# A change to a kernel

A Trainium2 kernel in Tile for eight cores. Each change is traced through the code before it is run; then its result is given, and at the end why.

## The inputs

From the reference program:

~~~python
kernel_name = 'mk_seq_preln_d1_jaxref_r8_70b0e6'
~~~

The reference program's inputs, by name, type and shape, before any split over the cores:

~~~text
L0_attn_x: bfloat16 [1, 1024, 256]
L0_attn_Wq: bfloat16 [256, 256]
L0_attn_bq: bfloat16 [256]
L0_attn_Wk: bfloat16 [256, 256]
L0_attn_bk: bfloat16 [256]
L0_attn_Wv: bfloat16 [256, 256]
L0_attn_bv: bfloat16 [256]
L0_attn_Wo: bfloat16 [256, 256]
L0_attn_bo: bfloat16 [256]
L0_ffn_gate_w: bfloat16 [256, 768]
L0_ffn_up_w: bfloat16 [256, 768]
L0_ffn_down_w: bfloat16 [768, 256]
L0_ffn_gate_scale: bfloat16 [768]
L0_ffn_up_scale: bfloat16 [768]
L0_ffn_down_scale: bfloat16 [256]
~~~

## The kernel

This version passes the check below.

~~~python
import numpy as np
import ml_dtypes
from contextlib import ExitStack
import concourse.bass as bass
from concourse import mybir
BF = mybir.dt.bfloat16
F32 = mybir.dt.float32
I16 = mybir.dt.int16
ALU = mybir.AluOpType
ACTF = mybir.ActivationFunctionType
NORM2_MAX = 240.0 ** 2
G8 = [list(range(8))]
ALL8 = ("core_a", "core_b", "hbm")
NH, E, FI = 16, 256, 768
def input_shard_spec():
    return {"L0_attn_x": (None, ALL8, None)}
def _const_tables():
    hm = np.zeros((128, 8, 128), np.float32)
    for p in range(128):
        hm[p, p // 16] = 1.0
    d = np.arange(128) % 16
    theta = np.power(10000.0, -(d // 2 * 2).astype(np.float64) / 16.0).astype(np.float32)
    sign = np.where(d % 2 == 0, -1.0, 1.0)
    slot = np.arange(128)
    per = []
    for r in range(8):
        mask = (slot[:, None] <= 8 * np.arange(16)[None, :] + r).astype(np.float64)
        ang = ((128 * r + slot)[None, :].astype(np.float32) * theta[:, None]).astype(np.float64)
        per.append(np.concatenate([np.cos(ang), np.sin(ang) * sign[:, None], mask], axis=1))
    b = lambda a: a.astype(ml_dtypes.bfloat16)
    cen = (np.eye(256) - 1.0 / 256).reshape(2, 128, 256).transpose(1, 0, 2).reshape(128, 512)
    shm = np.where(np.arange(1031)[None, :] - 7 <= 8 * slot[:, None], 0.0, -1e30)
    return b(shm), b(np.concatenate([hm.reshape(128, 1024), cen], axis=1)), b(np.concatenate(per, axis=0))
def kernel(tc, ins, outs):
    nc = tc.nc
    out = outs[0]
    shm_np, hm_np, tab_np = _const_tables()
    shm_d = nc.inline_tensor(shm_np, name="shifted_mask")
    hm_d = nc.inline_tensor(hm_np, name="head_tab")
    tab_d = nc.inline_tensor(tab_np, name="core_tab")
    V, S, P, G, SP = nc.vector, nc.scalar, nc.tensor, nc.gpsimd, nc.sync
    with ExitStack() as st:
        sb = st.enter_context(tc.sbuf_pool(name="sb", bufs=1))
        ps = st.enter_context(tc.psum_pool(name="ps", bufs=1))
        T = lambda shape, dt, name: sb.tile(shape, dt, name=name)
        B = lambda bank, shape, dt, name, off=0: ps.tile(shape, dt, name=name, offset=2048 * bank + off)
        st.enter_context(tc.manual_schedule())
        x_sb = T([128, E], BF, "x_sb"); xq_sb = T([128, E], BF, "xq_sb")
        tab = T([128, 272], BF, "tab"); ident = T([128, 128], BF, "ident"); hmc = T([128, 1536], BF, "hmc")
        hmx = hmc[:, 0:1024].rearrange("p (h q) -> p h q", h=8)
        cen = hmc[:, 1024:1536].rearrange("p (t e) -> p t e", t=2)
        wk = T([128, 2, E], BF, "wk"); wq = T([128, 2, E], BF, "wq")
        wv = T([128, 2, E], BF, "wv"); wo = T([128, 2, E], BF, "wo")
        brow = T([128, 3, E], BF, "brow"); brs = T([128, 2, E], BF, "brs"); borow = T([1, E], BF, "borow"); dsrow = T([1, E], BF, "dsrow"); gsrow = T([1, 2, 128], BF, "gsrow")
        fw = T([128, 768], BF, "fw")
        wt = lambda n: ins[n][:, :].rearrange("(t p) e -> p t e", p=128)
        row = lambda n: ins[n][:].rearrange("(o f) -> o f", o=1)
        V.memset(brow[:], 0.0)
        SP.dma_start(out=x_sb[:], in_=ins["L0_attn_x"][0])
        S.dma_start(out=wq[:], in_=wt("L0_attn_Wq"))
        S.dma_start(out=wk[:], in_=wt("L0_attn_Wk"))
        for i, b in enumerate(("bq", "bk", "bv")):
            G.dma_start(out=brow[0:1, i, :], in_=row("L0_attn_" + b))
        pid = SP.partition_id()
        S.dma_start(out=wv[:], in_=wt("L0_attn_Wv"))
        SP.dma_start(out=tab[:], in_=tab_d[bass.ds(pid * 128, 128), :])
        SP.dma_start(out=hmc[:], in_=hm_d[:, :])
        ti = SP.snap(pid * 3 // 4)
        SP.dma_start(out=fw[:, 0:256].rearrange("p (k c) -> p k c", k=2), in_=wt("L0_ffn_gate_w").rearrange("p k (t c) -> t p k c", t=6)[bass.ds(ti, 1)].rearrange("o p k c -> (o p) k c"))
        SP.dma_start(out=fw[:, 256:512].rearrange("p (k c) -> p k c", k=2), in_=wt("L0_ffn_up_w").rearrange("p k (t c) -> t p k c", t=6)[bass.ds(ti, 1)].rearrange("o p k c -> (o p) k c"))
        SP.dma_start(out=fw[:, 512:768], in_=ins["L0_ffn_down_w"][bass.ds(ti * 128, 128), :])
        SP.dma_start(out=wo[:], in_=wt("L0_attn_Wo"))
        SP.dma_start(out=gsrow[:, 0, :], in_=row("L0_ffn_gate_scale")[:, bass.ds(ti * 128, 128)])
        SP.dma_start(out=gsrow[:, 1, :], in_=row("L0_ffn_up_scale")[:, bass.ds(ti * 128, 128)])
        SP.dma_start(out=dsrow[:], in_=row("L0_ffn_down_scale"))
        SP.dma_start(out=borow[:], in_=row("L0_attn_bo"))
        mask = tab[:, 256:272]
        negm = T([128, 1024], BF, "negm")
        SP.dma_start(out=negm[:], in_=shm_d[:, bass.ds(7 - pid, 1024)])
        dz = T([128, 512], BF, "dz"); V.memset(dz[:], 0.0)
        mhalf = T([128, 1], F32, "mhalf"); V.memset(mhalf[:], -0.5)
        dum = T([128, 1], F32, "dum")
        S.activation(dum[:], mhalf[:], ACTF.Exp)
        onef = T([128, 128], BF, "onef"); V.memset(onef[:], 1.0)
        ones = onef[0:1, :]
        G.affine_select(out=ident[:], in_=onef[:], compare_op=ALU.is_equal, fill=0.0, base=0, pattern=[[-1, 128]], channel_multiplier=1)
        vp = T([128, NH, 17], BF, "vp")
        V.memset(vp[:, :, 16:17], 1.0)
        Pt = [T([128, 8, 128], BF, "P%d" % R) for R in range(8)]
        V.memset(Pt[4][:, :, 0:64], 0.0)
        V.memset(brs[:], 0.0)
        for R in (1, 2):
            V.memset(Pt[R][:, :, 0:16 * R], 0.0)
        dmy = B(7, [128, 512], F32, "dmy")
        def spin(n, w=512, d=None):
            for _ in range(n):
                P.matmul((d or dmy)[:, 0:w], lhsT=dz[:, 0:128], rhs=dz[:, 0:w], start=True, stop=True)
        def ln_stats(src, nm):
            stt = T([128, 6], F32, nm + "s"); mv = T([128, 2], F32, nm + "mv")
            ve = T([128, 1], F32, nm + "ve"); rs = T([128, 1], F32, nm + "rs")
            V.bn_stats(stt[:], src)
            V.bn_aggr(mv[:], stt[:])
            V.tensor_scalar(ve[:], mv[:, 1:2], 1e-5, None, ALU.add)
            G.tensor_tensor(rs[:], ve[:], mhalf[:], ALU.pow)
            return mv, rs
        def ln_apply(dst, src, st_):
            V.tensor_scalar(dst, src, st_[0][:, 0:1], st_[1][:], ALU.subtract, ALU.mult)
        swp = lambda ap: ap.rearrange("p (i s) -> p i s", s=2)[:, :, ::-1]
        def w_transpose(p, w, t):
            for k in range(2):
                P.transpose(p[:, k, :], w[:, t, k * 128:(k + 1) * 128], ident[:])
        def bias_mm(p, bi, half):
            for s in range(2):
                P.matmul(p[:, s, :], lhsT=(brs if s else brow)[:, bi, half * 128:half * 128 + 128], rhs=onef[:], start=(s == 0), stop=False, skip_group_check=True)
        def proj(p, wT, half):
            for s in range(2):
                for k in range(2):
                    P.matmul(p[:, s, :], lhsT=wT[half][s][:, k, :], rhs=xnT[:, k, :], start=False, stop=(k == 1), skip_group_check=True)
        kg = [T([128, 8, 128], BF, "kg%d" % i) for i in range(2)]
        qg = [T([128, 128], BF, "qg%d" % i) for i in range(2)]
        vg = T([128, 8, NH * 17], BF, "vg")
        wgl = T([128, 8, 768], BF, "wgl")
        ng = T([128, 8, 32], BF, "ng")
        ccm = tc.collective(replica_groups=G8, shared_outs=[xq_sb[:], kg[0][:], qg[0][:], qg[1][:], kg[1][:], vg[:], ng[:], wgl[:]], sems=8)
        cc = ccm.__enter__()
        sems = cc.sems
        waits = []
        def bcast(dst, src, **kw):
            i = len(waits)
            waits.append((sems[i], cc.remote_dma_broadcast_einops(dst, src, remote_sem=sems[i], **kw), dst))
        def acquire(*ids):
            for i in ids:
                cc.wait_inc(waits[i][0], waits[i][1], acquire=[waits[i][2]])
        wTs = {n: [[T([128, 2, 128], BF, "%sT%d%d" % (n, t, s)) for s in range(2)] for t in range(2)] for n in ("wq", "wk")}
        def evac_half(n, t, p):
            S.copy(wTs[n][t][0][:], p[:])
            S.copy(wTs[n][t][1][:].rearrange("p k (i s) -> p k i s", s=2), p[:].rearrange("p k (i s) -> p k i s", s=2)[:, :, :, ::-1])
        spin(5)
        stk = ln_stats(x_sb[:], "lnk")
        xn = T([128, E], BF, "xn"); xnT = T([128, 2, 128], BF, "xnT")
        ln_apply(xn[:], x_sb[:], stk)
        V.tensor_copy(brs[0:1].rearrange("p k (i s) -> p (k i) s", s=2), swp(brow[0:1, 0:2, :].rearrange("p k f -> p (k f)")))
        pwT = [B(i, [128, 2, 128], BF, "pw%d" % i) for i in range(4)]
        wl = (("wq", 0, wq), ("wk", 0, wk), ("wq", 1, wq), ("wk", 1, wk))
        def w_prep(i):
            n, t, w = wl[i]
            w_transpose(pwT[i], w, t)
            evac_half(n, t, pwT[i])
        w_prep(0)
        spin(1, 256)
        w_prep(1)
        w_prep(2)
        pq = [B(4, [128, 2, 128], F32, "pq0"), B(0, [128, 2, 128], F32, "pq1")]
        pk = [B(5, [128, 2, 128], F32, "pk0"), B(1, [128, 2, 128], F32, "pk1")]
        xp = B(6, [128, 2, 128], BF, "xp")
        for k in range(2):
            P.transpose(xp[:, k, :], xn[:, k * 128:(k + 1) * 128], ident[:])
        V.tensor_copy(xnT[:], xp[:])
        bcast(xq_sb[:], x_sb[:], rearrange="R (c S) f -> S (R c) f", sizes={"c": 16, "S": 8})
        for R in (3, 5):
            V.memset(Pt[R][:, :, 0:16 * R], 0.0)
        for R in (7, 6):
            G.memset(Pt[R][:, :, 0:16 * R], 0.0)
        w_prep(3)
        bias_mm(pq[0], 0, 0)
        bias_mm(pk[0], 1, 0)
        kT = [T([128, 128], BF, "kT%d" % i) for i in range(2)]
        qs = [T([128, 8, 16], BF, "qs%d" % i) for i in range(2)]
        t_ = {}
        def rmul(p, nm):
            t_[nm] = T([128, 2, 128], BF, "r" + nm)
            V.tensor_tensor(t_[nm][:], p[:], tab[:, 0:256].rearrange("p (s q) -> p s q", s=2), ALU.mult)
        def radd(dst, nm):
            r = (lambda ap: ap.rearrange("p (c s) -> p c s", s=8)) if nm[0] == "q" else (lambda ap: ap)
            V.tensor_tensor(dst, r(t_[nm][:, 0, :]), r(t_[nm][:, 1, :]), ALU.add)
        A2A = dict(rearrange="R p (S c) -> S p (R c)", sizes={"S": 8, "c": 16})
        qbd = [[T([128, 4, 128], BF, "qbd%d%d" % (i, g)) for g in range(2)] for i in range(2)]
        def expand(half):
            for hg in range(2):
                V.tensor_tensor(qbd[half][hg][:], qg[half][:].unsqueeze(1).broadcast_to([128, 4, 128]), hmx[:, 4 * hg:4 * hg + 4, :], ALU.mult)
        proj(pq[0], wTs["wq"], 0)
        rmul(pq[0], "q0")
        proj(pk[0], wTs["wk"], 0)
        rmul(pk[0], "k0")
        radd(qs[0][:].rearrange("p s c -> p c s"), "q0")
        radd(kT[0][:], "k0")
        bcast(qg[0][:], qs[0][:].rearrange("p s c -> p (s c)"), **A2A)
        bcast(kg[0][:], kT[0][:], repeat="R p f -> S p R f")
        wvT = T([128, 2, E], BF, "wvT"); woT = T([128, 2, E], BF, "woT"); woc = T([128, 2, E], BF, "woc")
        pwv = B(6, [128, 2, 2, 128], BF, "pwv")
        for t in range(2):
            w_transpose(pwv[:, t], wv, t)
        S.copy(wvT[:].rearrange("p k (t f) -> p t k f", t=2), pwv[:])
        bias_mm(pq[1], 0, 1)
        bias_mm(pk[1], 1, 1)
        proj(pq[1], wTs["wq"], 1)
        rmul(pq[1], "q1")
        proj(pk[1], wTs["wk"], 1)
        rmul(pk[1], "k1")
        pv = B(3, [128, E], F32, "pv")
        P.matmul(pv[:], lhsT=onef[:], rhs=brow[:, 2, :], start=True, stop=False)
        for k in range(2):
            P.matmul(pv[:], lhsT=xnT[:, k, :], rhs=wvT[:, k, :], start=False, stop=(k == 1))
        S.copy(vp[:, :, 0:16], pv[:].rearrange("p (h d) -> p h d", d=16))
        bcast(vg[:], vp[:].rearrange("p h d -> p (h d)"), repeat="R p f -> S p R f")
        acquire(1, 2)
        expand(0)
        radd(qs[1][:].rearrange("p s c -> p c s"), "q1")
        radd(kT[1][:], "k1")
        bcast(qg[1][:], qs[1][:].rearrange("p s c -> p (s c)"), **A2A)
        bcast(kg[1][:], kT[1][:], repeat="R p f -> S p R f")
        nrm = T([128, 32], BF, "nrm"); sq = [T([128, 128], BF, "sq%d" % i) for i in range(4)]
        for i, v in enumerate((kT[0][:], kT[1][:], qs[0][:].rearrange("p s c -> p (s c)"), qs[1][:].rearrange("p s c -> p (s c)"))):
            G.tensor_tensor(sq[i][:], v, v, ALU.mult)
        pwo = B(0, [128, 2, 2, 128], BF, "pwo"); pwc = B(1, [128, 2, E], F32, "pwc")
        for t in range(2):
            w_transpose(pwo[:, t], wo, t)
        for k in range(2):
            for t in range(2):
                P.matmul(pwc[:, k, :], lhsT=wo[:, t, k * 128:(k + 1) * 128], rhs=cen[:, t, :], start=(t == 0), stop=(t == 1))
        S.copy(woT[:].rearrange("p k (t f) -> p t k f", t=2), pwo[:])
        S.copy(woc[:], pwc[:])
        pgs = B(5, [128, 385], F32, "pgs")
        scl = T([128, 384], BF, "scl"); usb = T([128, 1], F32, "usb")
        P.matmul(pgs[:, 0:128], lhsT=ones, rhs=gsrow[:, 0, :], start=True, stop=True)
        P.matmul(pgs[:, 128:384], lhsT=ones, rhs=dsrow[:], start=True, stop=True)
        P.matmul(pgs[:, 384:385], lhsT=gsrow[:, 1, :], rhs=ones[:, 0:1], start=True, stop=True)
        V.tensor_copy(scl[:], pgs[:, 0:384])
        V.tensor_copy(usb[:], pgs[:, 384:385])
        acquire(0)
        px = B(7, [128, E], F32, "px")
        sx = T([128, 6], F32, "sx"); mx = T([128, 2], F32, "mx"); xbc = T([128, E], BF, "xbc")
        def x_bo(p):
            P.matmul(p, lhsT=ones, rhs=borow[:], start=True, stop=False)
            P.matmul(p, lhsT=ident[:], rhs=xq_sb[:], start=False, stop=True)
        x_bo(px[:])
        po = [B(6, [128, 8, 17], F32, "po0"), None]
        def po_zero(half):
            P.matmul(po[half][:].rearrange("p h d -> p (h d)"), lhsT=dz[:, 0:128], rhs=dz[:, 0:136], start=True, stop=True)
        fe = T([128, 768], BF, "fe"); fq = T([128, 768], BF, "fq")
        f2 = lambda t: t[:, 0:256].rearrange("p (k c) -> p k c", k=2)
        round_ops = [
            lambda: V.tensor_scalar(fe[:].bitcast(I16), fw[:].bitcast(I16), 0x7F80, None, ALU.bitwise_and),
            lambda: V.tensor_scalar(fe[:], fe[:], 2.0 ** -6, 24.0, ALU.max, ALU.mult),
            lambda: V.tensor_tensor(fw[:], fw[:], fe[:], ALU.add),
            lambda: (G.tensor_tensor(fw[:, 0:256], fw[:, 0:256], fe[:, 0:256], ALU.subtract),
                     G.tensor_tensor(fw[:, 512:768], fw[:, 512:768], fe[:, 512:768], ALU.subtract),
                     G.tensor_tensor(fq[:, 256:512], fw[:, 256:512], fe[:, 256:512], ALU.subtract)),
            lambda: V.tensor_tensor(f2(fq), f2(fw), scl[:, 0:128].unsqueeze(1).broadcast_to([128, 2, 128]), ALU.mult),
            lambda: V.scalar_tensor_tensor(fq[:, 512:768], fw[:, 512:768], usb[:], scl[:, 128:384], ALU.mult, ALU.mult),
        ]
        chunks = [(0, c) for c in ((4,), (0,), (1, 7), (2, 6), (3, 5))] + [(1, c) for c in ((0,), (1, 7), (2, 6), (3, 5), (4,))]
        SLB = (4, 2, 0)
        sviews = {}
        def smm(c):
            half, Rs = chunks[c]
            one = Rs == (4,)
            Sp = B(SLB[c % 3], [128, 2, 256 if one else 512], F32, "S%d" % c)
            off = 0
            views = []
            for R in Rs:
                w = 128 - 16 * R
                for hg in range(2):
                    P.matmul(Sp[:, hg, off:off + 4 * w].rearrange("p (h q) -> p h q", h=4), lhsT=kg[half][:, R, :],
                             rhs=qbd[half][hg][:, :, 16 * R:], start=True, stop=True)
                views.append((R, Sp[:, :, off:off + 4 * w].rearrange("p g (h q) -> p g h q", h=4)))
                off += 4 * w
            sviews[c] = views
        def exps(c):
            for R, v in sviews[c]:
                S.activation(Pt[R][:, :, 16 * R:].rearrange("p (g h) q -> p g h q", g=2), v, ACTF.Exp, scale=0.25)
        def masks(c):
            for R, v in sviews[c]:
                dg = Pt[R][:, :, 16 * R:16 * R + 16]
                V.tensor_tensor(dg, dg, mask.unsqueeze(1).broadcast_to([128, 8, 16]), ALU.mult)
        def scores(c):
            smm(c); exps(c); masks(c)
        def pvs(c):
            half, Rs = chunks[c]
            for R in Rs:
                for h in range(8):
                    P.matmul(po[half][:, h, :], lhsT=Pt[R][:, h, :], rhs=vg[:, R, (half * 8 + h) * 17:(half * 8 + h + 1) * 17],
                             start=False, stop=True, skip_group_check=True)
        oT = T([128, 2, 128], BF, "oT")
        def safe_attention():
            sm = T([128, 1024], F32, "sm"); pb = T([128, 1024], BF, "pb"); pbT = T([128, 8, 128], BF, "pbT")
            rm = T([128, 1], F32, "rm"); nb = T([128, 1], F32, "nb")
            for half in range(2):
                pof = B(3, [128, 8, 17], F32, "pof%d" % half)
                P.matmul(pof[:].rearrange("p h d -> p (h d)"), lhsT=dz[:, 0:128], rhs=dz[:, 0:136], start=True, stop=True)
                for h in range(8):
                    Sf = B(0, [128, 1024], F32, "Sf%d%d" % (half, h))
                    for b in range(2):
                        P.matmul(Sf[:, 512 * b:512 * b + 512], lhsT=qbd[half][h // 4][:, h % 4, :],
                                 rhs=kg[half][:, 4 * b:4 * b + 4, :].rearrange("p r k -> p (r k)"), start=True, stop=True)
                    for b in range(2):
                        V.tensor_tensor(sm[:, 512 * b:512 * b + 512], Sf[:, 512 * b:512 * b + 512], negm[:, 512 * b:512 * b + 512], ALU.add)
                    V.tensor_reduce(rm[:], sm[:], mybir.AxisListType.X, ALU.max)
                    V.tensor_scalar(nb[:], rm[:], -0.25, None, ALU.mult)
                    S.activation(pb[:], sm[:], ACTF.Exp, bias=nb[:], scale=0.25)
                    ptf = B(2, [128, 8, 128], BF, "ptf%d%d" % (half, h))
                    for R in range(8):
                        P.transpose(ptf[:, R, :], pb[:, 128 * R:128 * R + 128], ident[:])
                    V.tensor_copy(pbT[:], ptf[:])
                    for R in range(8):
                        P.matmul(pof[:, h, :], lhsT=pbT[:, R, :], rhs=vg[:, R, (half * 8 + h) * 17:(half * 8 + h + 1) * 17],
                                 start=False, stop=True, skip_group_check=True)
                rd = T([128, 8], F32, "rdf%d" % half); on = T([128, 8, 16], BF, "onf%d" % half)
                V.reciprocal(rd[:], pof[:, :, 16])
                V.tensor_tensor(on[:], pof[:, :, 0:16], rd[:].unsqueeze(2).broadcast_to([128, 8, 16]), ALU.mult)
                opf = B(4, [128, 128], BF, "opf%d" % half)
                P.transpose(opf[:], on[:].rearrange("p h d -> p (h d)"), ident[:])
                V.tensor_copy(oT[:, half, :], opf[:])
            x_bo(pw)
            x1c(xbc, ident[:], first=True)
            for half in range(2):
                P.matmul(pw, lhsT=oT[:, half, :], rhs=woT[:, half, :], start=False, stop=True, skip_group_check=True)
                x1c(woc[:, half], oT[:, half, :], last=half == 1)
        def normalise(half):
            rd = T([128, 8], F32, "rd%d" % half); on = T([128, 8, 16], BF, "on%d" % half)
            V.reciprocal(rd[:], po[half][:, :, 16])
            V.tensor_tensor(on[:], po[half][:, :, 0:16], rd[:].unsqueeze(2).broadcast_to([128, 8, 16]), ALU.mult)
            return on
        def o_transpose(half, on):
            P.transpose(op[half], on[:].rearrange("p h d -> p (h d)"), ident[:])
            V.tensor_copy(oT[:, half, :], op[half])
        scores(0)
        V.bn_stats(sx[:], px[:])
        V.bn_aggr(mx[:], sx[:])
        V.tensor_scalar(xbc[:], px[:], mx[:, 0:1], None, ALU.subtract)
        scores(1)
        po_zero(0)
        pn = B(7, [128, 32], F32, "pn")
        for i in range(4):
            P.matmul(pn[:, 8 * i:8 * i + 8], lhsT=sq[i][:], rhs=hmx[:, :, 0], start=True, stop=True)
        V.tensor_copy(nrm[:], pn[:])
        bcast(ng[:], nrm[:], repeat="R p f -> S p R f")
        round_ops[0](); round_ops[1]()
        scores(2)
        acquire(4)
        expand(1)
        acquire(3)
        scores(3)
        pvs(0)
        round_ops[2]()
        acquire(5)
        scores(4)
        pvs(1)
        round_ops[3]()
        scores(5)
        pvs(2)
        for f in round_ops[4:]:
            f()
        po[1] = B(7, [128, 8, 17], F32, "po1")
        po_zero(1)
        bcast(wgl[:], fq[:], repeat="R p f -> S p R f")
        scores(6)
        pvs(3)
        acquire(6)
        nm = T([128, 32], BF, "nm"); nmx = T([16, 2], F32, "nmx"); okf = T([16, 1], BF, "okf"); thr = T([16, 1], F32, "thr")
        flag = T([1, 1], mybir.dt.int32, "flag")
        V.memset(thr[:], NORM2_MAX)
        V.tensor_reduce(nm[:], ng[:].rearrange("p r c -> p c r"), mybir.AxisListType.X, ALU.max)
        ptn = B(2, [16, 2, 128], BF, "ptn")
        for i in range(2):
            P.transpose(ptn[:, i, :], nm[:, 16 * i:16 * i + 16], ident[:])
        V.tensor_reduce(nmx[:], ptn[:], mybir.AxisListType.X, ALU.max)
        V.scalar_tensor_tensor(okf[:], nmx[:, 0:1], nmx[:, 1:2], thr[:], ALU.mult, ALU.is_le)
        pfl = B(2, [1, 1], F32, "pfl")
        P.matmul(pfl[:], lhsT=okf[:], rhs=onef[0:16, 0:1], start=True, stop=True)
        V.tensor_copy(flag[:], pfl[:])
        acquire(7)
        ccm.__exit__(None, None, None)
        yg = T([128, 8, E], BF, "yg")
        cc2 = st.enter_context(tc.collective(replica_groups=G8, shared_outs=[yg[32 * a:32 * a + 32] for a in range(4)], sems=4))
        smm(7)
        exps(7)
        pvs(4)
        on0 = normalise(0)
        masks(7)
        smm(8)
        exps(8)
        t6 = B(6, [128, 512], F32, "t6")
        op = [t6[:, 256:320].bitcast(BF), None]
        pw = t6[:, 0:256]
        pvs(5)
        o_transpose(0, on0)
        masks(8)
        scores(9)
        pc = B(5, [128, 2, 128], F32, "pc")
        pvs(6)
        x_bo(pw)
        def x1c(lhs, rhs, first=False, last=False):
            for k in range(2):
                P.matmul(pc[:, k, :], lhsT=lhs[:, k * 128:k * 128 + 128], rhs=rhs, start=first and k == 0, stop=last, skip_group_check=True)
        x1c(xbc, ident[:], first=True)
        pvs(7)
        P.matmul(pw, lhsT=oT[:, 0, :], rhs=woT[:, 0, :], start=False, stop=True, skip_group_check=True)
        x1c(woc[:, 0], oT[:, 0, :])
        pvs(8)
        S.activation(dum[:], Pt[4][:, 0, 127:128], ACTF.Silu)
        pvs(9)
        fl = nc.values_load(flag[:], engines=[mybir.EngineType.PE, mybir.EngineType.Activation, mybir.EngineType.DVE], min_val=0, max_val=16)
        dmy = B(1, [128, 512], F32, "dmy1")
        op[1] = B(4, [128, 128], BF, "op1")[:]
        spin(2, 512, dmy)
        on1 = normalise(1)
        o_transpose(1, on1)
        spin(1, 512, dmy)
        P.matmul(pw, lhsT=oT[:, 1, :], rhs=woT[:, 1, :], start=False, stop=True, skip_group_check=True)
        x1c(woc[:, 1], oT[:, 1, :], last=True)
        with tc.If(fl < 16, preferred_fallthrough_block=False):
            safe_attention()
        spin(1, 512, B(1, [128, 512], F32, "dmy2"))
        hT = T([128, 2, 128], BF, "hT")
        S.copy(hT[:], pc[:])
        rs2 = ln_stats(pw, "ln2")[1]
        wsl = (wgl[:, 0:3:2], wgl[:, 3:5], wgl[:, 6:7], wgl[:, 7:8])
        fbank, tbank = (2, 3, 0, 1), (4, 5, 7, 2)
        pgu = []
        for g, w in enumerate(wsl):
            n = w.shape[1]
            pgu.append(B(fbank[g], [128, 2, n, 128], F32, "pgu%d" % g))
            for u in range(2):
                for k in range(2):
                    P.matmul(pgu[g][:, u], lhsT=hT[:, k, :], rhs=w[:, :, u * 256 + k * 128:u * 256 + (k + 1) * 128], start=(k == 0), stop=(k == 1))
        sgs, pfs = [], []
        for g, w in enumerate(wsl):
            n = w.shape[1]
            sg = T([128, n, 128], F32, "sg%d" % g); f = T([128, n, 128], BF, "f%d" % g)
            S.activation(sg[:], pgu[g][:, 0], ACTF.Silu, scale=rs2[:])
            V.scalar_tensor_tensor(f[:], pgu[g][:, 1], rs2[:], sg[:], ALU.mult, ALU.mult)
            sgs.append(f)
        def f_transpose(g):
            n = wsl[g].shape[1]
            pf = B(tbank[g], [128, n, 128], BF, "pf%d" % g); fT = T([128, n, 128], BF, "fT%d" % g)
            for t in range(n):
                P.transpose(pf[:, t, :], sgs[g][:, t, :], ident[:])
            (S.copy if g < 3 else V.tensor_copy)(fT[:], pf[:])
            pfs.append(fT)
        def down(g):
            for t in range(wsl[g].shape[1]):
                P.matmul(pw, lhsT=pfs[g][:, t, :], rhs=wsl[g][:, t, 512:768], start=False, stop=True, skip_group_check=True)
        f_transpose(0)
        f_transpose(1)
        f_transpose(2)
        down(0)
        f_transpose(3)
        down(1)
        down(2)
        down(3)
        ys = [T([128, E], BF, "y%d" % a) for a in range(4)]
        i2 = []
        for a in range(4):
            rows = slice(32 * a, 32 * a + 32)
            (S.copy if a % 2 else V.tensor_copy)(ys[a][rows], pw[rows])
            i2.append(cc2.remote_dma_broadcast_einops(yg[rows], ys[a][rows, :], remote_sem=cc2.sems[a], repeat="R p f -> S p R f"))
        for a in range(4):
            rows = slice(32 * a, 32 * a + 32)
            cc2.wait_inc(cc2.sems[a], i2[a], acquire=[yg[rows]])
            SP.dma_start(out=out[0, 256 * a:256 * a + 256, :].rearrange("(j r) e -> j (r e)", r=8), in_=yg[rows].rearrange("p r e -> p (r e)"))
~~~

## The check

Each version is built for the chip and then run in the instruction-level simulator with its race detector on. The run must end, and the outputs must be finite and agree with the reference within bounds. A version can fail by a data race, a semaphore race, a deadlock, NaN or inf, wrong values, a read of memory that it has not written, or a refusal by the build. The simulator fills memory that was never written with NaN and refuses most reads of bytes that still belong to an earlier tile. Tile gives a tile its slot at its first write; tiles of one tag take their slots in the order in which the code first writes them, while other ready work may be reordered; a deadlock over slots is found when the kernel is built.

## Change 1, to the kernel above

~~~diff
--- before.py
+++ after.py
@@ -76,7 +76,6 @@
         SP.dma_start(out=borow[:], in_=row("L0_attn_bo"))
         mask = tab[:, 256:272]
         negm = T([128, 1024], BF, "negm")
-        SP.dma_start(out=negm[:], in_=shm_d[:, bass.ds(7 - pid, 1024)])
         dz = T([128, 512], BF, "dz"); V.memset(dz[:], 0.0)
         mhalf = T([128, 1], F32, "mhalf"); V.memset(mhalf[:], -0.5)
         dum = T([128, 1], F32, "dum")
@@ -330,11 +329,6 @@
         V.tensor_scalar(xbc[:], px[:], mx[:, 0:1], None, ALU.subtract)
         scores(1)
         po_zero(0)
-        pn = B(7, [128, 32], F32, "pn")
-        for i in range(4):
-            P.matmul(pn[:, 8 * i:8 * i + 8], lhsT=sq[i][:], rhs=hmx[:, :, 0], start=True, stop=True)
-        V.tensor_copy(nrm[:], pn[:])
-        bcast(ng[:], nrm[:], repeat="R p f -> S p R f")
         round_ops[0](); round_ops[1]()
         scores(2)
         acquire(4)
@@ -342,6 +336,13 @@
         acquire(3)
         scores(3)
         pvs(0)
+        pn = B(7, [128, 32], F32, "pn")
+        for i in range(4):
+            P.matmul(pn[:, 8 * i:8 * i + 8], lhsT=sq[i][:], rhs=hmx[:, :, 0], start=True, stop=True)
+        V.tensor_copy(nrm[:], pn[:])
+        bcast(ng[:], nrm[:], repeat="R p f -> S p R f")
+        V.memset(negm[0:1, 0:1], 0.0)
+        SP.dma_start(out=negm[:], in_=shm_d[:, bass.ds(7 - pid, 1024)])
         round_ops[2]()
         acquire(5)
         scores(4)
@@ -351,35 +352,35 @@
         pvs(2)
         for f in round_ops[4:]:
             f()
-        po[1] = B(7, [128, 8, 17], F32, "po1")
-        po_zero(1)
         bcast(wgl[:], fq[:], repeat="R p f -> S p R f")
         scores(6)
         pvs(3)
         acquire(6)
+        acquire(7)
+        ccm.__exit__(None, None, None)
+        yg = T([128, 8, E], BF, "yg")
         nm = T([128, 32], BF, "nm"); nmx = T([16, 2], F32, "nmx"); okf = T([16, 1], BF, "okf"); thr = T([16, 1], F32, "thr")
         flag = T([1, 1], mybir.dt.int32, "flag")
         V.memset(thr[:], NORM2_MAX)
         V.tensor_reduce(nm[:], ng[:].rearrange("p r c -> p c r"), mybir.AxisListType.X, ALU.max)
-        ptn = B(2, [16, 2, 128], BF, "ptn")
-        for i in range(2):
-            P.transpose(ptn[:, i, :], nm[:, 16 * i:16 * i + 16], ident[:])
-        V.tensor_reduce(nmx[:], ptn[:], mybir.AxisListType.X, ALU.max)
-        V.scalar_tensor_tensor(okf[:], nmx[:, 0:1], nmx[:, 1:2], thr[:], ALU.mult, ALU.is_le)
-        pfl = B(2, [1, 1], F32, "pfl")
-        P.matmul(pfl[:], lhsT=okf[:], rhs=onef[0:16, 0:1], start=True, stop=True)
-        V.tensor_copy(flag[:], pfl[:])
-        acquire(7)
-        ccm.__exit__(None, None, None)
-        yg = T([128, 8, E], BF, "yg")
         cc2 = st.enter_context(tc.collective(replica_groups=G8, shared_outs=[yg[32 * a:32 * a + 32] for a in range(4)], sems=4))
         smm(7)
         exps(7)
         pvs(4)
         on0 = normalise(0)
+        ptn = B(7, [16, 2, 128], BF, "ptn")
+        for i in range(2):
+            P.transpose(ptn[:, i, :], nm[:, 16 * i:16 * i + 16], ident[:])
+        V.tensor_reduce(nmx[:], ptn[:], mybir.AxisListType.X, ALU.max)
+        V.scalar_tensor_tensor(okf[:], nmx[:, 0:1], nmx[:, 1:2], thr[:], ALU.mult, ALU.is_le)
         masks(7)
         smm(8)
         exps(8)
+        pfl = B(7, [1, 1], F32, "pfl")
+        P.matmul(pfl[:], lhsT=okf[:], rhs=onef[0:16, 0:1], start=True, stop=True)
+        V.tensor_copy(flag[:], pfl[:])
+        po[1] = B(7, [128, 8, 17], F32, "po1")
+        po_zero(1)
         t6 = B(6, [128, 512], F32, "t6")
         op = [t6[:, 256:320].bitcast(BF), None]
         pw = t6[:, 0:256]
@@ -398,9 +399,8 @@
         P.matmul(pw, lhsT=oT[:, 0, :], rhs=woT[:, 0, :], start=False, stop=True, skip_group_check=True)
         x1c(woc[:, 0], oT[:, 0, :])
         pvs(8)
-        S.activation(dum[:], Pt[4][:, 0, 127:128], ACTF.Silu)
         pvs(9)
-        fl = nc.values_load(flag[:], engines=[mybir.EngineType.PE, mybir.EngineType.Activation, mybir.EngineType.DVE], min_val=0, max_val=16)
+        fl = nc.values_load(flag[:], engines=[mybir.EngineType.PE, mybir.EngineType.Activation, mybir.EngineType.DVE, mybir.EngineType.Pool], min_val=0, max_val=16)
         dmy = B(1, [128, 512], F32, "dmy1")
         op[1] = B(4, [128, 128], BF, "op1")[:]
         spin(2, 512, dmy)
@@ -409,51 +409,58 @@
         spin(1, 512, dmy)
         P.matmul(pw, lhsT=oT[:, 1, :], rhs=woT[:, 1, :], start=False, stop=True, skip_group_check=True)
         x1c(woc[:, 1], oT[:, 1, :], last=True)
-        with tc.If(fl < 16, preferred_fallthrough_block=False):
+        ys = [T([128, E], BF, "y%d" % a) for a in range(4)]
+        def ffn(x):
+            S.activation(dum[:], mhalf[:], ACTF.Silu)
+            spin(1, 512, B(1, [128, 512], F32, "dmy2" + x))
+            hT = T([128, 2, 128], BF, "hT" + x)
+            S.copy(hT[:], pc[:])
+            rs2 = ln_stats(pw, "ln2" + x)[1]
+            wsl = (wgl[:, 0:3:2], wgl[:, 3:5], wgl[:, 6:7], wgl[:, 7:8])
+            fbank, tbank = (2, 3, 0, 1), (4, 5, 7, 2)
+            pgu = []
+            for g, w in enumerate(wsl):
+                n = w.shape[1]
+                pgu.append(B(fbank[g], [128, 2, n, 128], F32, "pgu%d" % g + x))
+                for u in range(2):
+                    for k in range(2):
+                        P.matmul(pgu[g][:, u], lhsT=hT[:, k, :], rhs=w[:, :, u * 256 + k * 128:u * 256 + (k + 1) * 128], start=(k == 0), stop=(k == 1))
+            sgs, pfs = [], []
+            for g, w in enumerate(wsl):
+                n = w.shape[1]
+                sg = T([128, n, 128], F32, "sg%d" % g + x); f = T([128, n, 128], BF, "f%d" % g + x)
+                S.activation(sg[:], pgu[g][:, 0], ACTF.Silu, scale=rs2[:])
+                V.scalar_tensor_tensor(f[:], pgu[g][:, 1], rs2[:], sg[:], ALU.mult, ALU.mult)
+                sgs.append(f)
+            def f_transpose(g):
+                n = wsl[g].shape[1]
+                pf = B(tbank[g], [128, n, 128], BF, "pf%d" % g + x); fT = T([128, n, 128], BF, "fT%d" % g + x)
+                for t in range(n):
+                    P.transpose(pf[:, t, :], sgs[g][:, t, :], ident[:])
+                (S.copy if g < 3 else V.tensor_copy)(fT[:], pf[:])
+                pfs.append(fT)
+            def down(g):
+                for t in range(wsl[g].shape[1]):
+                    P.matmul(pw, lhsT=pfs[g][:, t, :], rhs=wsl[g][:, t, 512:768], start=False, stop=True, skip_group_check=True)
+            f_transpose(0)
+            f_transpose(1)
+            f_transpose(2)
+            down(0)
+            f_transpose(3)
+            down(1)
+            down(2)
+            down(3)
+            for a in range(4):
+                rows = slice(32 * a, 32 * a + 32)
+                (S.copy if a % 2 else V.tensor_copy)(ys[a][rows], pw[rows])
+        with tc.If(fl < 16, preferred_fallthrough_block=False) as cmp:
             safe_attention()
-        spin(1, 512, B(1, [128, 512], F32, "dmy2"))
-        hT = T([128, 2, 128], BF, "hT")
-        S.copy(hT[:], pc[:])
-        rs2 = ln_stats(pw, "ln2")[1]
-        wsl = (wgl[:, 0:3:2], wgl[:, 3:5], wgl[:, 6:7], wgl[:, 7:8])
-        fbank, tbank = (2, 3, 0, 1), (4, 5, 7, 2)
-        pgu = []
-        for g, w in enumerate(wsl):
-            n = w.shape[1]
-            pgu.append(B(fbank[g], [128, 2, n, 128], F32, "pgu%d" % g))
-            for u in range(2):
-                for k in range(2):
-                    P.matmul(pgu[g][:, u], lhsT=hT[:, k, :], rhs=w[:, :, u * 256 + k * 128:u * 256 + (k + 1) * 128], start=(k == 0), stop=(k == 1))
-        sgs, pfs = [], []
-        for g, w in enumerate(wsl):
-            n = w.shape[1]
-            sg = T([128, n, 128], F32, "sg%d" % g); f = T([128, n, 128], BF, "f%d" % g)
-            S.activation(sg[:], pgu[g][:, 0], ACTF.Silu, scale=rs2[:])
-            V.scalar_tensor_tensor(f[:], pgu[g][:, 1], rs2[:], sg[:], ALU.mult, ALU.mult)
-            sgs.append(f)
-        def f_transpose(g):
-            n = wsl[g].shape[1]
-            pf = B(tbank[g], [128, n, 128], BF, "pf%d" % g); fT = T([128, n, 128], BF, "fT%d" % g)
-            for t in range(n):
-                P.transpose(pf[:, t, :], sgs[g][:, t, :], ident[:])
-            (S.copy if g < 3 else V.tensor_copy)(fT[:], pf[:])
-            pfs.append(fT)
-        def down(g):
-            for t in range(wsl[g].shape[1]):
-                P.matmul(pw, lhsT=pfs[g][:, t, :], rhs=wsl[g][:, t, 512:768], start=False, stop=True, skip_group_check=True)
-        f_transpose(0)
-        f_transpose(1)
-        f_transpose(2)
-        down(0)
-        f_transpose(3)
-        down(1)
-        down(2)
-        down(3)
-        ys = [T([128, E], BF, "y%d" % a) for a in range(4)]
+            ffn("s")
+        with cmp.Else():
+            ffn("f")
         i2 = []
         for a in range(4):
             rows = slice(32 * a, 32 * a + 32)
-            (S.copy if a % 2 else V.tensor_copy)(ys[a][rows], pw[rows])
             i2.append(cc2.remote_dma_broadcast_einops(yg[rows], ys[a][rows, :], remote_sem=cc2.sems[a], repeat="R p f -> S p R f"))
         for a in range(4):
             rows = slice(32 * a, 32 * a + 32)
~~~

### Trace

1. Hunks in order.
 - Hunk 1 drops the early SP load of `negm` from `shm_d`.
 - Hunks 2 and 3 move the `pn` block (bank 7, `nrm`, `bcast(ng)`) behind `pvs(0)`, and add a one-element memset of `negm` followed by its SP load.
 - Hunk 4 moves `po[1]`/`po_zero(1)` behind `exps(8)`, puts `acquire(7)`, `ccm.__exit__` and `yg` ahead of the norm check, and moves `ptn` and `pfl` from bank 2 to bank 7.
 - Hunk 5 drops the early `Silu` warm-up and adds Pool to `values_load`.
 - Hunk 6 wraps the FFN in `ffn(x)`, traced twice: `ffn("s")` inside the `If` after `safe_attention()`, and `ffn("f")` in the `Else`. `ys` is created before the `If` and written in both arms.

2. Broadcast numbering. `bcast` uses `i = len(waits)`, so indices follow call order. The order is xq 0, qg0 1, kg0 2, vg 3, qg1 4, kg1 5. `ng` comes next even after the move, because `pvs(0)` holds no broadcast: index 6. `wgl` is 7. Each `acquire` keeps its meaning, and the order matches `shared_outs`. `acquire(6)` still follows its broadcast.

3. Does the late `pn` land on live data in bank 7? The earlier tenant `px` is read by `V.bn_stats(sx[:], px[:])` and by the `xbc` subtraction, both before `scores(1)`. `po[1]` no longer takes the bank before chunk 5. `sq[i]` comes from Pool much earlier. `pn` is clear of both neighbours.

4. Bank 7 through the norm check. The tenants in order are `pn`, `ptn`, `pfl`, `po1`. `ptn` (16 partitions, 2 × 128 × 2 = 512 bytes) is read by the `nmx` reduce. `pfl` needs `okf`, which needs `nmx`, so its write follows that read by data. `po_zero(1)` follows `V.tensor_copy(flag[:], pfl[:])` in program order and takes over the same bytes, the kind of reuse Tile orders. The first half-1 product is `pvs(5)`, since chunks 0 to 4 are half 0, and it comes after `po_zero(1)`. The zeroing matmul with `start=True` sets the written-bits that the `start=False` products add onto. The accumulator is sound.

5. Is there a queue cycle there? On VectorE the order is `nm` reduce, `normalise(0)`, `nmx`, `okf`, `masks(7)`, `flag` copy. On TensorE it is `smm(7)`, `pvs(4)`, `ptn` transposes, `smm(8)`, `pfl`, `po_zero(1)`, `pvs(5)`. Every wait points to an earlier line: `normalise(0)` to `pvs(4)`, the transposes to `nm`, `masks(7)` to `exps(7)`, `pfl` to `okf`. No cycle.

6. Score banks. `SLB[c % 3]` gives chunk 7 banks 2-3, chunk 8 banks 0-1 and chunk 9 banks 4-5. With `ptn` and `pfl` out of bank 2, chunk 7 follows chunk 4 there directly, and `exps(4)` has read it. Nothing is lost.

7. `ng` is now reduced after `ccm.__exit__`. Its arrival is taken by `acquire(6)`, which stands before the exit, and `ng` is a named SBUF tile that no later tile names. The reduce reads landed bytes.

8. `negm`: the memset writes one element on VectorE, then SP overwrites the whole tile. The DMA must wait for that memset, a write-after-write that Tile tracks. The only reader is in `safe_attention`, later. `7 - pid` runs from 7 to 0, so columns 0 to 1030 of the 1031-wide table are covered. In bounds.

9. `values_load` with Pool. The body now has `G.tensor_tensor(rs[:], ve[:], mhalf[:], ALU.pow)` through `ln_stats`, so Pool takes the branch and needs the value. The engines in both arms are TensorE, ScalarE, VectorE and Pool, and all four are listed. Pool reads `flag` from SBUF, not PSUM. The Silu warm-up reads `mhalf`, written at the start.

10. SBUF growth. The second copy adds `hT` 512, `sg` 6 × 512 = 3072, `f` 1536 and `fT` 1536 bytes plus small statistics, under 7 KiB. That is small, so no total is needed.

11. `ys`: both arms write `ys[a][rows]` for a = 0 to 3, and the broadcasts read them after the arms join. Whichever arm runs, the 32 rows of each are written.

12. PSUM inside the two arms. Does any tile from before the branch meet a successor in the first arm and yet get used in the second?
 - `pw` is in bank 6, and no FFN tile sits there.
 - `op1` in bank 4, `po1` in bank 7 and `dmy1` in bank 1 have their last uses before the `If`.
 - `pc` is `B(5, [128, 2, 128], F32, "pc")`: bank 5, bytes 0 to 1023.
 - `tbank = (4, 5, 7, 2)` puts `pf1` in bank 5, bytes 0 to 511.

13. Follow `pc` in traced order. In `ffn("s")`, `S.copy(hT[:], pc[:])` reads it, then `f_transpose(1)` first-writes `pf1s` on those bytes. Then `ffn("f")` traces `S.copy(hT[:], pc[:])` again, for `hTf`. In the code before the change the only copy from `pc` came before `pf1`, so the handover ran one way. Now an access to `pc` lies after its successor's first write.

14. What does that do to slots? Tile gives `pf1s` its place at its first write, which needs `pc` released, and the release of a tile depends on all its accessors. One accessor is the `hTf` copy in the `Else`, part of the same `If`/`Else`, a discrete unit that contains the `pf1s` write. So `pf1s` waits for `pc`'s release, and that release, which waits for the `Else` copy too, comes only after the whole `If`/`Else` unit, which holds the `pf1s` write. This leaves no other order.

15. Could the arms being exclusive at run time save it? With ordinary inputs `fl` is 16 and only the `Else` runs, so on the chip `pc` would still hold its data. Allocation, however, happens at build over both arms. If the builder forks its slot state per arm, or treats explicit-offset tiles by address dependences alone, this closes. No printed line shows either.

16. Other `s`/`f` pairs, such as `pgu0s` then `pgu0f` in bank 2, have the old tile's accessors all in the earlier arm, so no backward wait arises.

17. Weighing. The bank 7 chain, broadcast indices, `negm` reload and Pool branch all close. The one open fault is `pc` in bank 5, needed by `ffn("f")` after `pf1s` claims the bytes. It would be met at build on every schedule, before any simulation, as a slot wait that never ends. A builder that separates the arms would let the version pass. The forecast is a deadlock found at build.

Verdict before the run: it deadlocks (chance of passing: 36 in 100).

### Result

The version deadlocked.

~~~text
concourse.bass_interp.DeadlockException: Deadlock detected!
Tile pf1s_1139 (needed by I-1141, InstMatmult from kernel.py::439) is waiting for a slot of tag 'offset=10240 bytes=2048 bufs=1 align_bytes=32' of pool 'ps' (bufs=1); all of that tag's slots are held by pc_540.
If the tiles on a line above must be live at the same time, raise bufs= for their tag or give some of them another tag.
If tiles on the same bytes must be live at the same time, give one of them other bytes, for example with offset= or a larger ring window.
Core 0, ins I-1142, InstMatmult from kernel.py::439 deadlocked waiting for instruction I-1141, InstMatmult from kernel.py::439 to start in instruction I-1142
Core 0, ins I-1143, InstTensorCopy from kernel.py::440 deadlocked waiting for instruction I-1142, InstMatmult from kernel.py::439 to complete in instruction I-1143
Core 0, ins I-1143, InstTensorCopy from kernel.py::440 deadlocked waiting for instruction I-1141, InstMatmult from kernel.py::439 to complete in instruction I-1143
Core 0, ins I-1146, InstMatmult from kernel.py::439 deadlocked waiting for instruction I-1142, InstMatmult from kernel.py::439 to start in instruction I-1146
Core 0, ins I-1147, InstTensorCopy from kernel.py::440 deadlocked waiting for instruction I-1143, InstTensorCopy from kernel.py::440 to start in instruction I-1147
Core 0, ins I-1148, InstMatmult from kernel.py::444 deadlocked waiting for instruction I-1146, InstMatmult from kernel.py::439 to start in instruction I-1148
Core 0, ins I-1149, InstMatmult from kernel.py::444 deadlocked waiting for instruction I-1148, InstMatmult from kernel.py::444 to start in instruction I-1149
Core 0, ins I-1152, InstMatmult from kernel.py::439 deadlocked waiting for instruction I-1149, InstMatmult from kernel.py::444 to start in instruction I-1152
Core 0, ins I-1153, InstTensorCopy from kernel.py::440 deadlocked waiting for instruction I-1152, InstMa
~~~

## Trying a fix

Steps 13 and 14 found this fault: offset=10240 is 5 × 2048, bank 5, where `pc_540` keeps the slot that `pf1s_1139` needs for I-1141. `pf1` needs a bank that no tile used in both arms holds; `pgu1` is finished with bank 3 once `f1` exists.

~~~diff
--- before.py
+++ after.py
@@ -418,5 +418,5 @@
             rs2 = ln_stats(pw, "ln2" + x)[1]
             wsl = (wgl[:, 0:3:2], wgl[:, 3:5], wgl[:, 6:7], wgl[:, 7:8])
-            fbank, tbank = (2, 3, 0, 1), (4, 5, 7, 2)
+            fbank, tbank = (2, 3, 0, 1), (4, 3, 7, 2)
             pgu = []
             for g, w in enumerate(wsl):
~~~

Bank 5 then gets no successor to `pc` in either arm, and `pw` already has bank 6 to itself. In bank 3, `pgu1` has its last reads in the two instructions that produce `f1`, which the `pf1` transposes need anyway, so no backward wait arises. `pf1s` and `pgu1f` are each used in one arm alone. The remaining risk is a second fault that the build stop hid, such as in the join of `ys` or the late `negm` load. Chance of passing: 85 in 100.

The patched version passed the check.

The run confirms that `pf1` in bank 5 was the fault and that the check found no second one behind it; the patched version was not run on a chip. The patch cures the fault for the check. It gives up no part of the change and adds no wait, since the `pf1` transposes wait for `f1` anyway. By the code, bank 4 should also do, with a wait for the copy out of `pf0`; that was not run.

## Why change 1 failed

A tile's release depends on all its accessors, and slots are allotted over both arms, so exclusive arms do not help. An access in either arm to a tile written before the branch therefore keeps the slot from every tile that the arms would first write there. Before the change the FFN was traced once, after the join, with its only read of `pc` ahead of the first write of `pf1`.

On a chip. The build stops while the instructions are being ordered, so no program exists and nothing reaches a chip.

The trace in hindsight. Steps 12 to 14 decided it, and they hold.

Step 6 is false in "chunk 9 banks 4-5": chunk 9 is `(4,)`, so `Sp` is [128, 2, 256] in F32, 2048 bytes, bank 4 alone. Nothing rested on it. Step 2 is false in "the order matches `shared_outs`": the broadcasts run xq, qg0, kg0, vg, qg1, kg1, ng, wgl, while `shared_outs` lists xq, kg0, qg0, qg1, kg1, vg, ng, wgl. The passing kernel has the same mismatch, and each `acquire` goes by the index in `waits`. Step 3 is also wrong that `po[1]` "no longer takes the bank before chunk 5": it came after `scores(5)` before the change too, and it still comes before `pvs(5)`; what matters is that it comes after `pn`.

The doubt in step 15, whether the builder forks its slot state per arm or treats explicit-offset tiles by address alone, rested on unseen builder behaviour; the result shows only that neither gives `pf1s` the bytes of `pc` here. The patched version passes with the bank 7 chain, the `negm` reload and the Pool branch unchanged.

To carry over. When a block is duplicated into both arms of an `If`/`Else`, list every tile written before the branch that either arm, or the code after the join, still reads or writes, and check that nothing in either arm is given that tile's slot: the later access keeps the slot held until the `If`/`Else` ends.
